# A change to a kernel

A Trainium2 kernel in raw Bass for eight cores. Each change is traced through the code before it is run; then its result is given, and at the end why.

## The inputs

From the reference program:

~~~python
kernel_name = 'mk_decoder_preln_d1_seqx_r8_8889a7'
~~~

The reference program's inputs, by name, type and shape, before any split over the cores:

~~~text
x: float32 [8, 256, 256]
ctx_2048: float32 [8, 1601, 256]
L0_attn_Wq: float32 [256, 2048]
L0_attn_Wk: float32 [256, 512]
L0_attn_Wv: float32 [256, 512]
L0_attn_Wo: float32 [2048, 256]
L0_xattn_q_w: float32 [256, 256]
L0_xattn_q_b: float32 [256]
L0_xattn_k_w: float32 [256, 256]
L0_xattn_k_b: float32 [256]
L0_xattn_v_w: float32 [256, 256]
L0_xattn_v_b: float32 [256]
L0_xattn_k_img_w: float32 [256, 256]
L0_xattn_k_img_b: float32 [256]
L0_xattn_v_img_w: float32 [256, 256]
L0_xattn_v_img_b: float32 [256]
L0_xattn_o_w: float32 [256, 256]
L0_xattn_o_b: float32 [256]
L0_xattn_norm_q_w: float32 [256]
L0_xattn_norm_k_w: float32 [256]
L0_xattn_norm_k_img_w: float32 [256]
L0_ffn_Wr: float32 [256, 8]
L0_ffn_Wg: float32 [8, 256, 256]
L0_ffn_Wu: float32 [8, 256, 256]
L0_ffn_Wd: float32 [8, 256, 256]
~~~

## The kernel

This version passes the check below. Parts that the changes do not touch are left out, as marked.

~~~python
import concourse.bass as bass
from concourse import mybir
from contextlib import ExitStack
F32 = mybir.dt.float32
BF16 = mybir.dt.bfloat16
F32R = mybir.dt.float32r
I32 = mybir.dt.int32
ALU = mybir.AluOpType
ACT = mybir.ActivationFunctionType
X_AXIS = mybir.AxisListType.X
P = 128
CORES, S, D = 8, 256, 256
NT = S // P
FT = D // P
LN_EPS, RMS_EPS = 1e-5, 1e-6
HQ, HKV, HD, WIN = 16, 4, 128, 64
NBLK = S // WIN
NSTEP = NBLK * 2
P_RING = 4
NH, XD = 16, 16
N_TXT, N_IMG = 1344, 257
NKEY = N_TXT + N_IMG
KT_TILES = -(-NKEY // P)
LAST = NKEY - (KT_TILES - 1) * P
MIX = N_TXT // P
HALF = N_TXT - MIX * P
NG = 4
GH = NH // NG
PHASES = [(g, qt) for qt in range(NT) for g in range(NG)]
NPH = len(PHASES)
NPAIR = NPH // 2
PSTEPS = -(-KT_TILES // 2)
XSTEP = NPH * PSTEPS
PARTS = [(0, 0), (1, 0), (2, 0), (0, 1), (1, 1), (0, 2), (1, 2)]
QSLOT = [(0, 3), (3, 5), (5, 7)]
NPART = len(PARTS)
KROWS = XD * NPART
XROWS = KROWS + 2
TOPROW = XD * (NPART - 1)
MAXN = N_TXT // 3
MAX_CHUNKS = [(0, MAXN), (MAXN, MAXN), (2 * MAXN, MAXN), (N_TXT, N_IMG)]
NCHK = len(MAX_CHUNKS)
NO_SCORE = -3e38
XP_RING = 3
KW_RING = 3
CHUNKS = [(0, 2), (2, 4), (4, 6), (6, 8), (8, 10), (10, 11), (11, 13)]
NCH = len(CHUNKS)
SPLIT = range(1, 5)
KEARLY = 3
NORM_BATCHES = [(0, 6), (6, 13)]
VW = XD + 1
E, F = 8, 256
W_OWN = 4
W_RAW = 2
NEWTON = 3
def kinds_of(t):
    return [(0, 0, P)] if t < MIX else [(0, 0, HALF), (1, HALF, P)] if t == MIX else [(1, 0, key_count(t))]
def chunk_of(t):
    return next((j, t - t0) for j, (t0, t1) in enumerate(CHUNKS) if t0 <= t < t1)
def v_slots(t):
    return (t,) if t < MIX else (MIX, MIX + 1) if t == MIX else (t + 1,)
def key_count(t):
    return LAST if t == KT_TILES - 1 else P
def chunk_keys(j):
    return CHUNKS[j][0] * P, min(CHUNKS[j][1] * P, NKEY)
def key_kinds(j):
    k0, k1 = chunk_keys(j)
    return [(w, max(k0, a), min(k1, b)) for w, a, b in ((0, 0, N_TXT), (1, N_TXT, NKEY)) if max(k0, a) < min(k1, b)]
EARLY = 3
def maxima(ph):
    return [("mx", ph, h, c) for h in range(GH) for c in range(NCHK)]
def step_tiles(s):
    i = s % PSTEPS
    return range(2 * i, min(2 * i + 2, KT_TILES))
FRONT = [(("aq", 0), 0), (("aq", 1), 1), (("ak", 2), 1), (("ak", 3), 2), (("vt", 0), 1), (("vt", 1), 0),
         (("aq", 2), 1), (("aq", 3), 2), (("aq", 4), 1), (("kind",), 0), (("aq", 5), 1), (("aq", 6), 0), (("aq", 7), 0)]
class Context:
    def __init__(self):
        self.made, self.squared = 0, 0
        self.after = [(6, g) for g in ([("kr", 0)], [], [("sc", 0)], [("kt", 0), ("sc", 1), ("ks", 0)],
                                       [("kp", 0), ("kt", 1), ("sc", 2), ("ks", 1)], [("kp", 1), ("kt", 2), ("ks", 2)])]
        self.after += [(13, g) for g in ([("kr", 1), ("kp", 2), ("ka",)], [], [("sc", 3)], [("kt", 3), ("sc", 4)],
                                         [("ks", 3), ("kt", 4), ("sc", 5)], [("ks", 4), ("kt", 5), ("kp", 3), ("sc", 6)],
                                         [("ks", 5), ("kt", 6), ("kp", 4)], [("ks", 6), ("kp", 5)],
                                         [("kp", 6), ("krow",)] + [("kd", g) for g in range(NG)])]
    def product(self, ahead=True):
        t = self.made
        self.made += 1
        j, i = chunk_of(t)
        last = t + 1 == CHUNKS[j][1]
        return [("kv", t)] + self.squares(t) + ([("ct", j + 2)] if ahead and last and j + 2 < NCH else [])
    def squares(self, until):
        out = [("sq", t) for t in range(self.squared, until)]
        self.squared = until
        return out
    def next(self):
        if not self.after or self.after[0][0] > self.made:
            return []
        need, group = self.after.pop(0)
        return (self.squares(need) if self.squared < need else []) + group
def schedule():
    context = Context()
    two = context.product() + context.product(ahead=False)
    ev = [("ln",), ("ct", 0)] + [e for e in two if e[0] == "kv"] + [("xs",), ("xt",)] + [e for e in two if e[0] == "sq"]
# ... lines 105 to 110 left out
    def some(n):
        return [early.pop(0) for _ in range(min(n, len(early)))]
    half = NSTEP // 2
# ... lines 114 to 144 left out
    for at, steps in ((31, [("atr", 0)]), (32, [("oproj", 0), ("ln3", 0)]), (35, [("ln3a", 0)]), (37, [("cT", 0)])):
        end[at] += steps
    for e, at in ((0, 12), (1, 19), (2, 26), (3, 38), (4, 43), (5, 48)):
        end[at] += [("ws", e), ("wd", e + W_RAW)]
    end[48] += [("wr",)]
    for s in range(XSTEP):
        ev += [("st", s)] + mid[s]
        if s:
            ev += [("pv", s - 1)]
        if s and s % (2 * PSTEPS) == 0:
            ev += [("oev", s // (2 * PSTEPS) - 1)]
        ev += end[s]
    ev += [("pv", XSTEP - 1), ("oev", NPAIR - 1), ("warm", 0, 3), ("otr", NPAIR - 1), ("warm", 0, 6), ("atr", 1), ("warm", 0, 2),
           ("oproj", 1), ("warm", 0, 18), ("ln3", 1), ("cT", 1), ("warm", 0, 3)]
    ev += [("gu", 0), ("router",), ("hi", 0), ("gates",)]
    for e in range(1, E - 1):
        ev += [("gu", e)] + ([("dn", e - 1)] if e < E - 2 else []) + [("hi", e)] + ([("ws", e + W_OWN + 1)] if e <= 2 else [])
    ev += [("gu", E - 1), ("dn", E - 3), ("hi", E - 1), ("dn", E - 2)] + [("dl", t) for t in range(NT)]
    return ev
SCHEDULE = schedule()
MISC1 = dict.fromkeys(("ct", "kv", "kt", "xT", "q", "qx", "mx"), (6, 7))
MISC3 = dict.fromkeys(("mx", "mpost", "xT", "q", "qx", "otr", "atr", "oproj", "cT"), (4, 5, 7))
BANKS = [MISC1 | dict.fromkeys(("xt", "ak", "aq", "vt", "v"), (4, 5)) | {"s": (0, 1), "t": (2, 3)},
         dict.fromkeys(("xT", "q", "qx"), (6,)) | {"v": (4, 7), "o": (5,), "s": (0, 1), "t": (2, 3), "mx": (0, 1, 2, 3)},
         MISC3 | {"st": (0, 2), "gu": (0, 2), "router": (7,), "dn": (4, 5), "dl": (5, 0)}]
O_BANK = 6
def bank_uses():
    used, turn, place, stretch, before = [0] * 8, {}, {}, 0, None
    for e in SCHEDULE:
        if e[0] == ("o", "mred")[min(stretch, 1)] and stretch < 2:
            stretch, turn = stretch + 1, {}
            before = list(used)
        e = e[:2] if e[0] == "o" else e
        banks = BANKS[stretch].get(e[0])
        if banks and e not in place:
            k = turn.get(banks, 0)
            turn[banks] = k + 1
            b = banks[k % len(banks)]
            place[e] = (b, used[b])
            used[b] += 1
    return place, before
PLACE, USED_BEFORE = bank_uses()
def decoder_layer(nc, a, out):
    ctx = ExitStack()
    with ctx:
        def sb(name, shape, dt=F32, stack=ctx):
            return stack.enter_context(nc.sbuf_tensor(name, shape, dt))
        def sem(name):
            return ctx.enter_context(nc.semaphore(name))
        X = sb("X", [P, NT, D])
        ident = sb("ident", [P, P])
# ... lines 196 to 211 left out
        w3p = []
# ... lines 213 to 215 left out
        KS = [m[:, :].bitcast(BF16).rearrange("p (g h n) -> p g h n", g=2, h=4) for m in (ks01_made, ks23_wq)]
        QS = sb("QS", [P, NG, 4, S], BF16)
# ... lines 218 to 229 left out
        with ExitStack() as sa:
            XT = sb("XT", [P, FT, S], stack=sa)
# ... lines 232 to 238 left out
            XN = made[:, at[5]:at[5] + NT * D].rearrange("p (t n) -> p t n", t=NT)
# ... lines 240 to 244 left out
            VT = wv_vt[:, FT * HKV * HD:].rearrange("p (h n) -> p h n", h=HKV)
            kw = wv_vt[:, 0:KW_RING * FT * 2 * P].rearrange("p (r f n) -> p r f n", r=KW_RING, f=FT)
            wo = sb("wo", [P, HQ, D], stack=sa)
            QT = sb("QT", [P, NBLK, HQ, WIN], stack=sa)
            KT = sb("KT", [P, HKV, S], stack=sa)
            V = sb("V", [P, 3, HKV * HD], stack=sa)
            PA = sb("PA", [P, P_RING, 512], stack=sa)
            PT = sb("PT", [P, 2, 512], stack=sa)
# ... lines 253 to 255 left out
            OT = sb("OT", [P, HQ, S], stack=sa)
# ... lines 257 to 262 left out
            ctxk = sb("ctxk", [P, KT_TILES, D], stack=sa)
            kindf = QS[0:2, :, :, :].rearrange("p g h n -> p (g h n)").bitcast(F32)[:, 0:NKEY]
            kind = qparts[0:2, :, :, :].rearrange("p u h n -> p (u h n)")[:, 0:NKEY]
            sumsq = sb("sumsq", [P, KT_TILES], stack=sa)
            k_rstd = sb("k_rstd", [P, KT_TILES], stack=sa)
        with ExitStack() as sc:
            attnT = sb("attnT", [P, FT, S], stack=sc)
            XN3 = sb("XN3", [P, NT, D], stack=sc)
            XT3 = sb("XT3", [P, 2, FT, S], F32R, stack=sc)
            silu = sb("silu", [P, 2, FT * S], stack=sc)
            hf = sb("hf", [P, 2, FT * S], stack=sc)
            hT = sb("hT", [P, 2, 2, FT, S], F32R, stack=sc)
            PX = sb("PX", [P, XP_RING, 2, 512], stack=sc)
            Osb = sb("Osb", [P, 2, S], stack=sc)
            attn = sb("attn", [P, NT, D], stack=sc)
            oinv = sb("oinv", [P, 2, 2, 4], stack=sc)
            otmp = sb("otmp", [P, 2, 64], stack=sc)
            wr = sb("wr", [P, FT, E], stack=sc)
            wrp = sb("wrp", [P, 2, FT, E], F32R, stack=sc)
            tri = sb("tri", [P, E, E], stack=sc)
            w3 = sb("w3", [P, W_RAW, 3, FT, F], stack=sc)
            w3p = [sb(f"w3p{k}", [P, 2, 3, FT, F], F32R, stack=sc) for k in range(W_OWN)] + w3p
            logit = sb("logit", [P, NT, E], stack=sc)
            prob = sb("prob", [P, NT, E], stack=sc)
            beats = sb("beats", [P, NT, E, E], stack=sc)
            ties = sb("ties", [P, NT, E, E], stack=sc)
            rank = sb("rank", [P, NT, E], stack=sc)
            gate = sb("gate", [P, NT, E], stack=sc)
            top = sb("top", [P, NT], stack=sc)
            topsum = sb("topsum", [P, NT], stack=sc)
        psum = ctx.enter_context(nc.psum_tensor("psum", [P, 8, 512], F32))
        bank = [psum[:, b, :] for b in range(8)]
        bank_full = [sem(f"bank_full{b}") for b in range(8)]
        bank_free = [sem(f"bank_free{b}") for b in range(8)]
        chain, pool_chain = sem("chain"), sem("pool_chain")
        load_x, load_ident, load_mask = sem("load_x"), sem("load_ident"), sem("load_mask")
        load_k, load_v, load_o = sem("load_k"), sem("load_v"), sem("load_o")
        load_q = [sem(f"load_q{q}") for q in range(4)]
        load_kind, load_norm, load_xq, load_xo = sem("load_kind"), sem("load_norm"), sem("load_xq"), sem("load_xo")
        load_xkv = [sem("load_xkv_txt"), sem("load_xkv_img")]
        load_kvb = [sem("load_kvb_txt"), sem("load_kvb_img")]
        exp_first = sem("exp_first")
        xkv_hi, xkv_lo, ctx_hi = sem("xkv_hi"), sem("xkv_lo"), sem("ctx_hi")
        ctx_loaded = [sem(f"ctx_loaded{i}") for i in range(4)]
        const_ready = sem("const_ready")
        sums_cleared = sem("sums_cleared")
        v_init = sem("v_init")
        kind_cast, kind_rows = sem("kind_cast"), sem("kind_rows")
        xn_ready = sem("xn_ready")
        a_negmax, a_norm = sem("a_negmax"), sem("a_norm")
        sq_done, k_root, k_scaled = sem("sq_done"), sem("k_root"), sem("k_scaled")
        k_first, k_second, k_split = sem("k_first"), sem("k_second"), sem("k_split")
        ks_loaded = [sem(f"ks_loaded{g}") for g in range(NG)]
        b_xn, x_biased = sem("b_xn"), sem("x_biased")
# ... lines 317 to 323 left out
        w_hi, w_late, w_lo = sem("w_hi"), sem("w_late"), sem("w_lo")
        c_xn, c_xhi, c_shift, c_exp = sem("c_xn"), sem("c_xhi"), sem("c_shift"), sem("c_exp")
        c_silu, c_hhi, c_hlo = sem("c_silu"), sem("c_hhi"), sem("c_hlo")
        stored = sem("stored")
        block = ctx.enter_context(nc.Block())
        def wait_full(eng, *e):
            b, n = PLACE[e]
            eng.wait_ge(bank_full[b], n + 1)
        def wait_read(eng, *e):
            b, n = PLACE[e]
            eng.wait_ge(bank_free[b], n + 1)
        def wait_all_read(eng, steps):
            last = {}
            for e in steps:
                b, n = PLACE[e]
                last[b] = max(last.get(b, 0), n + 1)
            for b, n in sorted(last.items()):
                eng.wait_ge(bank_free[b], n)
        def link_on(eng, semaphore):
            count = [0]
            def link(ins):
                count[0] += 1
                ins.then_inc(semaphore, 1)
                eng.wait_ge(semaphore, count[0])
            return link
        @block.sync
        def _(sp):
            def load_heads(w, n, h0, h1, done):
                sp.dma_start(w[:, :, h0 * HD:h1 * HD],
                             a[n][:, h0 * HD:h1 * HD].rearrange("(f p) n -> p f n", p=P)).then_inc(done, 16)
            def wt(name):
                return a[name].rearrange("(f p) n -> p f n", p=P)
            c_ = a["ctx"]
            def load_text(t0, t1, done):
                sp.dma_start(ctxk[:, t0:t1, :], c_[N_IMG + t0 * P:N_IMG + t1 * P, :].rearrange("(t p) d -> p t d", p=P)).then_inc(done, 16)
            def load_kv(i, s):
                sp.dma_start(xkv_w[i][:, :, 0:D], wt(f"wT_k{s}")).then_inc(load_xkv[i], 16)
                sp.dma_start(xkv_w[i][:, :, D:2 * D], wt(f"wT_v{s}")).then_inc(load_xkv[i], 16)
            def load_kv_bias(i, s):
                sp.dma_start(xkv_b[i][:, 0:D], a[f"L0_xattn_k{s}_b"].partition_broadcast(P)).then_inc(load_kvb[i], 16)
                sp.dma_start(xkv_b[i][:, D:2 * D], a[f"L0_xattn_v{s}_b"].partition_broadcast(P)).then_inc(load_kvb[i], 16)
            def kind_row(half):
                sp.dma_start(KS[half][KROWS:XROWS, :, :, :].rearrange("p g h n -> p (g h) n"),
                             kind.unsqueeze(1).to_broadcast([2, NH // 2, NKEY])).then_inc(kind_rows, 16)
            def key_copies(g, k0, k1):
                half, r = divmod(g, 2)
                for i, (pk, _) in enumerate(PARTS):
                    sp.dma_start(KS[half][XD * i:XD * (i + 1), r, :, k0:k1], kp[64 * r:64 * r + 64, pk, half, k0:k1]).then_inc(ks_loaded[g], 16)
            load_text(0, 2, ctx_loaded[0])
            sp.dma_start(ident[:, :], a["c_ident"]).then_inc(load_ident, 16)
            load_kv(0, "")
            sp.dma_start(X[:, :, :], a["x"].rearrange("(t p) d -> p t d", p=P)).then_inc(load_x, 16)
# ... lines 376 to 402 left out
            for e in SCHEDULE:
# ... lines 404 to 422 left out
                elif kind_ == "wd":
# ... lines 424 to 428 left out
                    if ex >= W_RAW:
                        sp.wait_ge(w_lo, ex - W_RAW + 1)
                    for j, n in enumerate(("L0_ffn_Wg", "L0_ffn_Wu", "L0_ffn_Wd")):
                        sp.dma_start(w3[:, ex % W_RAW, j, :, :], a[n][ex].rearrange("(f p) n -> p f n", p=P)).then_inc(load_w[ex % W_RAW], 16)
            for t in range(NT):
                wait_read(sp, "dl", t)
                sp.dma_start(out[t * P:(t + 1) * P, :], X[:, t, :]).then_inc(stored, 16)
            sp.wait_ge(stored, 16 * NT)
        @block.tensor
        def _(pe):
            def product(dst, stationary, moving, first, last):
                for k, (s_, m_) in enumerate(((0, 0), (0, 1), (1, 0))):
                    mm = pe.matmul(dst, stationary(s_), moving(m_), start=first and k == 0, stop=last and k == 2)
                return mm
            def project(dst, w, head):
                for f in range(FT):
                    mm = pe.matmul(dst, w[:, f, head * HD:(head + 1) * HD], XT[:, f, :], start=(f == 0), stop=(f == FT - 1))
                return mm
            pe.wait_ge(load_ident, 16)
            OBv = bank[O_BANK].rearrange("p (k q) -> p k q", k=2)
            for e in SCHEDULE:
                kind_, arg = e[0], e[1:]
                e = e[:2] if kind_ == "o" else e
                if e in PLACE:
                    b, n = PLACE[e]
                    if n:
                        pe.wait_ge(bank_free[b], n)
                    dst, done = bank[b], bank_full[b]
                if kind_ == "warm":
                    b, n = arg
                    wait_read(pe, "st", XSTEP - 2)
                    for k in range(n):
                        pe.matmul(bank[b], identb[:, :], identb[:, :].unsqueeze(1).to_broadcast([P, 4, P]), start=True, stop=True)
                elif kind_ == "xt":
                    pe.wait_ge(xn_ready, 1)
                    for f in range(FT):
                        for u in range(NT):
                            mm = pe.transpose(dst[:, f * S + u * P:f * S + (u + 1) * P], XN[:, u, f * P:(f + 1) * P], ident[:, :])
                    mm.then_inc(done, 1)
                elif kind_ == "ak":
                    k = arg[0]
                    if k == 0:
                        wait_read(pe, "xt")
# ... lines 472 to 601 left out
                elif kind_ == "st":
                    s = arg[0]
                    g, qt = PHASES[s // PSTEPS]
                    if s < 2:
                        pe.wait_ge(bank_free[b + 1], USED_BEFORE[b + 1])
                    if s == 0:
                        pe.wait_ge(kind_rows, 32)
# ... lines 609 to 616 left out
                elif kind_ == "pv":
# ... lines 618 to 620 left out
                    if s == 0:
                        pe.wait_ge(bank_free[O_BANK], USED_BEFORE[O_BANK])
                        wait_all_read(pe, [("kv", k) for k in range(KT_TILES)])
                    if s and s % (2 * PSTEPS) == 0:
                        pe.wait_ge(o_evac, ph // 2)
                    wait_read(pe, "st", s)
                    for k, t in enumerate(step_tiles(s)):
                        kn = key_count(t)
# ... lines 629 to 641 left out
                elif kind_ == "atr":
                    u = arg[0]
                    wait_all_read(pe, [("otr", 2 * u), ("otr", 2 * u + 1)])
                    for f in range(FT):
                        mm = pe.transpose(dst[:, f * P:(f + 1) * P], attn[:, u, f * P:(f + 1) * P], ident[:, :])
                    mm.then_inc(done, 1)
                elif kind_ == "oproj":
                    u = arg[0]
                    pe.wait_ge(load_xo, 32)
                    wait_read(pe, "atr", u)
                    for f in range(FT):
                        mm = pe.matmul(dst[:, 0:D], attnT[:, f, u * P:(u + 1) * P], xo_w[:, f, :], start=(f == 0), stop=(f == FT - 1))
                    mm.then_inc(done, 1)
                elif kind_ == "cT":
                    u = arg[0]
                    pe.wait_ge(c_xn, u + 1)
                    for f in range(FT):
                        mm = pe.transpose(dst[:, f * P:(f + 1) * P], XN3[:, u, f * P:(f + 1) * P], ident[:, :])
                    mm.then_inc(done, 1)
                elif kind_ == "router":
                    pe.wait_ge(wr_split, 2)
                    for t in range(NT):
                        for f in range(FT):
                            mm = product(dst[:, t * E:(t + 1) * E], lambda p: XT3[:, p, f, t * P:(t + 1) * P],
                                         lambda p: wrp[:, p, f, :], f == 0, f == FT - 1)
                    mm.then_inc(done, 1)
                elif kind_ == "gu":
                    ex = arg[0]
                    if ex == 0:
                        wait_all_read(pe, [("cT", u) for u in range(NT)])
                    pe.wait_ge(w_lo, ex + 1)
                    for j in range(2):
                        for m in range(FT):
                            for f in range(FT):
                                mm = product(bank[b + j][:, m * S:(m + 1) * S], lambda p: w3p[ex][:, p, j, f, m * P:(m + 1) * P],
                                             lambda p: XT3[:, p, f, :], f == 0, f == FT - 1)
                    mm.then_inc(done, 1)
                elif kind_ == "dn":
                    ex = arg[0]
                    pe.wait_ge(c_hlo, ex + 1)
                    for t in range(NT):
                        for m in range(FT):
                            mm = product(dst[:, t * D:(t + 1) * D], lambda p: hT[:, ex % 2, p, m, t * P:(t + 1) * P],
                                         lambda p: w3p[ex][:, p, 2, m, :], m == 0, m == FT - 1)
                    mm.then_inc(done, 1)
                elif kind_ == "dl":
                    t, ex = arg[0], E - 1
                    pe.wait_ge(c_hlo, ex + 1)
                    for m in range(FT):
                        mm = product(dst[:, 0:D], lambda p: hT[:, ex % 2, p, m, t * P:(t + 1) * P],
                                     lambda p: w3p[ex][:, p, 2, m, :], m == 0, m == FT - 1)
                    mm.then_inc(done, 1)
        @block.scalar
        def _(act):
            act.wait_ge(sums_cleared, 2)
            act.activation(sumsq[:, 0:1], sumsq[:, 0:1], ACT.Exp).then_inc(exp_first, 1)
            act.wait_ge(exp_first, 1)
            for e in SCHEDULE:
                kind_, arg = e[0], e[1:]
                if e in PLACE:
# ... lines 702 to 704 left out
                if kind_ == "xt":
                    wait_full(act, *e)
                    act.activation(XT[:, :, :], src_f, ACT.Copy).then_inc(done, 1)
                elif kind_ == "kind":
                    act.wait_ge(load_kind, 16)
                    act.activation(kind, kindf, ACT.Copy).then_inc(kind_cast, 1)
                elif kind_ == "aq":
                    k = arg[0]
                    wait_full(act, *e)
                    act.activation(QT[:, :, 2 * k:2 * k + 2, :].rearrange("p b h q -> p h b q"),
                                   src.rearrange("p (h b q) -> p h b q", h=2, b=NBLK), ACT.Copy).then_inc(done, 1)
                elif kind_ == "e":
                    i = arg[0]
# ... lines 718 to 722 left out
                    for q in range(4):
                        ins = act.activation(PA[:, i % P_RING, q * P:(q + 1) * P], src[:, q * P:(q + 1) * P], ACT.Exp,
                                             bias=negmax[:, i % P_RING, q:q + 1], scale=1.0 / HD,
                                             accum_out=rowsum[:, i % P_RING, q:q + 1])
                    ins.then_inc(done, 1)
                elif kind_ == "t":
                    i = arg[0]
                    wait_full(act, *e)
                    if i >= 2:
                        wait_full(act, "v", i - 2)
                    act.activation(PT[:, i % 2, :], src, ACT.Copy).then_inc(done, 1)
                elif kind_ == "ct":
                    k0, k1 = chunk_keys(arg[0])
                    wait_full(act, *e)
                    if arg[0] in SPLIT:
                        act.activation(ctx_hl[:, arg[0] % 2, 0, :, :], src_f, ACT.Copy).then_inc(ctx_hi, 1)
                    else:
                        act.activation(ctxT[:, arg[0] % 2, :, 0:k1 - k0], src_f[:, :, 0:k1 - k0], ACT.Copy).then_inc(done, 1)
                elif kind_ == "xs":
                    act.wait_ge(load_xkv[0], 32)
                    act.activation(xkv_hl[:, 0, :, :], xkv_w[0], ACT.Copy).then_inc(xkv_hi, 1)
                elif kind_ == "sq":
                    t = arg[0]
# ... lines 746 to 750 left out
                elif kind_ == "kt":
# ... lines 752 to 756 left out
                    for w, s0, s1 in key_kinds(j):
                        for f in range(FT):
                            part = src_f[:, f, s0 - k0:s1 - k0]
                            ins = act.activation(kp[:, 0, f, s0:s1], part, ACT.Copy, scale=norm_k[:, w, f:f + 1])
                    ins.then_inc(k_first, 1)
                elif kind_ == "kp":
                    j = arg[0]
                    k0, k1 = chunk_keys(j)
                    wait_read(act, "kt", j)
                    act.activation(kp[:, 1, :, k0:k1], kw[:, j % KW_RING, :, 0:k1 - k0], ACT.Copy).then_inc(k_second, 1)
                elif kind_ == "xT":
                    u = arg[0]
                    wait_full(act, *e)
                    act.activation(xT[:, :, u * P:(u + 1) * P], src[:, 0:D].rearrange("p (f n) -> p f n", f=FT), ACT.Copy).then_inc(done, 1)
                elif kind_ == "qsq":
                    u = arg[0]
# ... lines 773 to 778 left out
                elif kind_ == "qc":
# ... lines 780 to 782 left out
                    act.activation(qpart[:, u, :, s0 + 1:s1, :],
                                   qpart[:, u, :, s0:s0 + 1, :].to_broadcast([P, NH, s1 - s0 - 1, XD]), ACT.Copy).then_inc(q_copied, 1)
                elif kind_ == "qx":
                    u, g = arg
                    wait_full(act, *e)
                    act.activation(QS[0:KROWS, g, :, u * P:(u + 1) * P], src[0:KROWS, :].rearrange("p (h n) -> p h n", h=4),
                                   ACT.Copy).then_inc(done, 1)
                elif kind_ == "mpost":
                    g, qt = PHASES[arg[0]]
                    wait_full(act, *e)
                    act.activation(QS[TOPROW:XROWS, g, :, qt * P:(qt + 1) * P], src[TOPROW:XROWS, :].rearrange("p (h n) -> p h n", h=GH),
                                   ACT.Copy).then_inc(done, 1)
                elif kind_ == "st":
                    s = arg[0]
# ... lines 797 to 801 left out
                elif kind_ == "oev":
                    o = arg[0]
                    act.wait_ge(pv_done, 2 * PSTEPS * (o + 1))
                    if o:
                        wait_full(act, "otr", o - 1)
                    act.activation(Osb[:, :, :], bank[O_BANK].rearrange("p (k q) -> p k q", k=2), ACT.Copy).then_inc(o_evac, 1)
                elif kind_ == "atr":
                    wait_full(act, *e)
                    act.activation(attnT[:, :, arg[0] * P:(arg[0] + 1) * P], src[:, 0:D].rearrange("p (f n) -> p f n", f=FT), ACT.Copy).then_inc(done, 1)
                elif kind_ == "wr":
                    act.wait_ge(load_r, 32)
                    act.activation(wrp[:, 0, :, :], wr[:, :, :], ACT.Copy).then_inc(wr_split, 1)
                elif kind_ == "ws" and arg[0] >= W_OWN + 2:
                    ex = arg[0]
                    act.wait_ge(load_w[ex % W_RAW], 48 * (ex // W_RAW + 1))
                    wait_full(act, "st", XSTEP - 1)
                    act.activation(w3p[ex][:, 0, :, :, :], w3[:, ex % W_RAW, :, :, :], ACT.Copy).then_inc(w_late, 1)
                elif kind_ == "cT":
                    wait_full(act, *e)
                    act.activation(XT3[:, 0, :, arg[0] * P:(arg[0] + 1) * P], src[:, 0:D].rearrange("p (f n) -> p f n", f=FT), ACT.Copy).then_inc(c_xhi, 1)
                elif kind_ == "router":
                    act.wait_ge(c_shift, 1)
                    act.activation(prob[:, :, :], logit[:, :, :], ACT.Exp).then_inc(c_exp, 1)
                elif kind_ == "gu":
                    ex = arg[0]
                    wait_full(act, *e)
                    act.activation(silu[:, ex % 2, :], bank[b], ACT.Silu).then_inc(c_silu, 1)
                elif kind_ == "hi":
                    ex = arg[0]
                    wait_read(act, "gu", ex)
                    if ex >= 2:
                        wait_full(act, "dn", ex - 2)
                    act.activation(hT[:, ex % 2, 0, :, :], hf[:, ex % 2, :].rearrange("p (m n) -> p m n", m=FT), ACT.Copy).then_inc(c_hhi, 1)
        @block.vector
        def _(dve):
            link = link_on(dve, chain)
            def inverse_root(src, scale, eps, n, result):
                v, t, y = newton_v[:, 0:n], newton_t[:, 0:n], newton_y[:, 0:n].bitcast(F32)
                half = newton_h[:, 0:n]
                dve.tensor_scalar(half, src, -0.5 * scale, -0.5 * eps, ALU.mult, ALU.add)
                link(dve.tensor_scalar(v, src, scale, eps, ALU.mult, ALU.add))
                link(dve.tensor_scalar(newton_y[:, 0:n], v.bitcast(I32), -0.5, float(0x5F3759DF), ALU.mult, ALU.add))
                for k in range(NEWTON):
                    if n <= 2:
                        for c in range(n):
# ... lines 847 to 854 left out
            def layer_norm(tiles, dst):
                t0, t1 = tiles[0], tiles[-1] + 1
                for t in tiles:
                    ins = dve.bn_stats(stats[:, t, :], X[:, t, :])
                link(ins)
                for t in tiles:
                    ins = dve.bn_aggr(meanvar[:, t, :], stats[:, t, :])
                link(ins)
                inverse_root(meanvar[:, t0:t1, 1], 1.0, LN_EPS, len(tiles), rstd[:, t0:t1])
                for t in tiles:
                    ins = dve.tensor_scalar(dst[:, t, :], X[:, t, :], meanvar[:, t, 0:1], rstd[:, t:t + 1], ALU.subtract, ALU.mult)
                return ins
# ... lines 867 to 869 left out
            for e in SCHEDULE:
# ... lines 871 to 882 left out
                elif kind_ == "vt":
# ... lines 884 to 886 left out
                    dve.tensor_copy(V[:, t, :], src)
                    dve.tensor_copy(V[lo:hi, 2, :], src[lo:hi, :]).then_inc(done, 1)
                elif kind_ == "s":
                    r = arg[0] % P_RING
                    wait_full(dve, *e)
                    link(dve.tensor_reduce(rowmax[:, r, :], src.rearrange("p (q k) -> p q k", q=4), X_AXIS, ALU.max))
                    dve.tensor_scalar(negmax[:, r, :], rowmax[:, r, :], -1.0 / HD, None, ALU.mult).then_inc(a_negmax, 1)
                elif kind_ == "n":
                    r = arg[0] % P_RING
                    wait_read(dve, "s", arg[0])
                    link(dve.reciprocal(rowinv[:, r, :], rowsum[:, r, :]))
                    pv = PA[:, r, :].rearrange("p (q k) -> p q k", q=4)
                    dve.tensor_tensor(pv, pv, rowinv[:, r, :].unsqueeze(2).to_broadcast([P, 4, P]), ALU.mult).then_inc(a_norm, 1)
                elif kind_ == "vc":
                    blk, j = divmod(arg[0], 2)
# ... lines 902 to 913 left out
                elif kind_ == "ct" and arg[0] in SPLIT:
                    j = arg[0]
                    dve.wait_ge(ctx_hi, j - SPLIT[0] + 1)
                    dve.tensor_tensor(ctx_hl[:, j % 2, 1, :, :], src.rearrange("p (f n) -> p f n", f=FT), ctx_hl[:, j % 2, 0, :, :].bitcast(F32),
                                      ALU.subtract).then_inc(done, 1)
                elif kind_ == "kv":
                    t = arg[0]
# ... lines 921 to 960 left out
                elif kind_ == "q":
# ... lines 962 to 964 left out
                    dve.scalar_tensor_tensor(out=qraw[:, u, :], in0=src[:, 0:D], scalar=rstd[:, u:u + 1], in1=xq_b[:, :],
                                             op0=ALU.mult, op1=ALU.add).then_inc(done, 1)
                elif kind_ == "qr":
                    u = arg[0]
# ... lines 969 to 980 left out
                    dve.wait_ge(q_parts, 3 * u + 2)
                    dve.tensor_tensor(part[2], res, part[1], ALU.subtract).then_inc(q_parts, 1)
                elif kind_ == "mx":
                    ph, h, c = arg
# ... lines 985 to 993 left out
                elif kind_ == "otr":
# ... lines 995 to 999 left out
                    for kd in range(2):
                        ins = dve.tensor_tensor(scaled[kd], ov[:, kd, :, :, 0:XD], oinv[:, kd, :, :].unsqueeze(3).to_broadcast([P, 2, 4, XD]), ALU.mult)
                    ins.then_inc(o_scaled, 1)
                    dve.wait_ge(o_scaled, arg[0] + 1)
                    dve.tensor_tensor(attn[:, qt, P * half:P * (half + 1)].rearrange("p (g h d) -> p g h d", g=2, h=4), scaled[1], scaled[0],
# ... lines 1005 to 1010 left out
                elif kind_ == "ln3":
                    u = arg[0]
                    wait_read(dve, "oproj", u)
                    if u:
                        layer_norm([u], XN3).then_inc(c_xn, 1)
# ... lines 1016 to 1018 left out
                elif kind_ == "ln3a":
                    u = arg[0]
                    dve.wait_ge(c_root, 1)
                    dve.tensor_scalar(XN3[:, u, :], X[:, u, :], meanvar[:, u, 0:1], rstd[:, u:u + 1], ALU.subtract, ALU.mult).then_inc(c_xn, 1)
                elif kind_ == "cT":
                    u = arg[0]
                    dve.wait_ge(c_xhi, u + 1)
                    dve.tensor_tensor(XT3[:, 1, :, u * P:(u + 1) * P], src[:, 0:D].rearrange("p (f n) -> p f n", f=FT),
                                      XT3[:, 0, :, u * P:(u + 1) * P].bitcast(F32), ALU.subtract).then_inc(done, 1)
                elif kind_ == "router":
                    wait_full(dve, *e)
                    lv = src[:, 0:NT * E].rearrange("p (t e) -> p t e", e=E)
                    link(dve.tensor_reduce(top[:, :], lv, X_AXIS, ALU.max))
                    dve.tensor_tensor(logit[:, :, :], lv, top[:, :].unsqueeze(2).to_broadcast([P, NT, E]), ALU.subtract).then_inc(c_shift, 1)
                elif kind_ == "gates":
                    dve.wait_ge(c_exp, 1)
# ... lines 1035 to 1037 left out
                    dve.tensor_tensor(beats[:, :, :, :], pj, pi, ALU.is_gt)
                    link(dve.tensor_tensor(ties[:, :, :, :], pj, pi, ALU.is_equal))
                    link(dve.tensor_tensor(ties[:, :, :, :], ties[:, :, :, :], tri[:, :, :].unsqueeze(1).to_broadcast([P, NT, E, E]), ALU.mult))
                    link(dve.tensor_tensor(beats[:, :, :, :], beats[:, :, :, :], ties[:, :, :, :], ALU.add))
                    link(dve.tensor_reduce(rank[:, :, :], beats[:, :, :, :], X_AXIS, ALU.add))
                    link(dve.scalar_tensor_tensor(out=gate[:, :, :], in0=rank[:, :, :], scalar=1.5, in1=prob[:, :, :],
                                                  op0=ALU.is_lt, op1=ALU.mult))
                    link(dve.tensor_reduce(topsum[:, :], gate[:, :, :], X_AXIS, ALU.add))
                    link(dve.reciprocal(top[:, :], topsum[:, :]))
                    link(dve.tensor_tensor(gate[:, :, :], gate[:, :, :], top[:, :].unsqueeze(2).to_broadcast([P, NT, E]), ALU.mult))
                elif kind_ == "gu":
                    ex = arg[0]
                    dve.wait_ge(c_silu, ex + 1)
                    if ex >= 2:
                        dve.wait_ge(c_hlo, ex - 1)
                    dve.tensor_tensor(hf[:, ex % 2, :], silu[:, ex % 2, :], bank[b + 1], ALU.mult).then_inc(done, 1)
                elif kind_ == "hi":
                    ex = arg[0]
                    dve.wait_ge(c_hhi, ex + 1)
                    dve.tensor_tensor(hT[:, ex % 2, 1, :, :], hf[:, ex % 2, :].rearrange("p (m n) -> p m n", m=FT),
                                      hT[:, ex % 2, 0, :, :].bitcast(F32), ALU.subtract).then_inc(c_hlo, 1)
                elif kind_ == "dn":
                    ex = arg[0]
                    wait_full(dve, *e)
                    if ex:
                        wait_read(dve, "dn", ex - 1)
                    for t in range(NT):
                        ins = dve.scalar_tensor_tensor(out=X[:, t, :], in0=src[:, t * D:(t + 1) * D], scalar=gate[:, t, ex:ex + 1],
                                                       in1=X[:, t, :], op0=ALU.mult, op1=ALU.add)
                    ins.then_inc(done, 1)
                elif kind_ == "dl":
                    t = arg[0]
                    wait_full(dve, *e)
                    wait_read(dve, "dn", E - 2)
                    dve.scalar_tensor_tensor(out=X[:, t, :], in0=src[:, 0:D], scalar=gate[:, t, E - 1:E], in1=X[:, t, :],
                                             op0=ALU.mult, op1=ALU.add).then_inc(done, 1)
        @block.gpsimd
        def _(pool):
            link = link_on(pool, pool_chain)
            def inverse_root(src, scale, eps, y):
                n = y.shape[1]
                v, t = (k[:, 0:n] for k in pool_newton)
                link(pool.tensor_scalar(v, src, scale, eps, ALU.mult, ALU.add))
                link(pool.tensor_tensor(y, v, minus_half[:, 0:n], ALU.pow))
                link(pool.tensor_tensor(t, y, y, ALU.mult))
                link(pool.tensor_tensor(t, t, v, ALU.mult))
                link(pool.tensor_scalar(t, t, -0.5, 1.5, ALU.mult, ALU.add))
                return pool.tensor_tensor(y, y, t, ALU.mult)
# ... lines 1086 to 1091 left out
            pool.wait_ge(xkv_hi, 1)
            pool.tensor_tensor(xkv_hl[:, 1, :, :], xkv_w[0], xkv_hl[:, 0, :, :].bitcast(F32), ALU.subtract).then_inc(xkv_lo, 1)
            pool.wait_ge(load_ident, 16)
            pool.wait_ge(load_mask, 16)
            pool.tensor_copy(identb[:, :], ident[:, :])
            for m in range(4):
                ins = pool.tensor_copy(mask[:, :, m, :], maskf[:, :, :])
            ins.then_inc(const_ready, 1)
            for e in SCHEDULE:
                kind_, arg = e[0], e[1:]
# ... lines 1102 to 1113 left out
                elif kind_ == "kp":
                    j = arg[0]
                    k0, k1 = chunk_keys(j)
                    pool.wait_ge(k_second, j + 1)
                    pool.tensor_tensor(kp[:, 2, :, k0:k1], kw[:, j % KW_RING, :, 0:k1 - k0], kp[:, 1, :, k0:k1], ALU.subtract).then_inc(k_split, 1)
                elif kind_ == "xb":
                    u = arg[0]
# ... lines 1121 to 1126 left out
                elif kind_ == "wr":
                    pool.wait_ge(wr_split, 1)
                    pool.tensor_tensor(wrp[:, 1, :, :], wr[:, :, :], wrp[:, 0, :, :].bitcast(F32), ALU.subtract).then_inc(wr_split, 1)
                elif kind_ == "ws":
                    ex = arg[0]
                    if ex == 0:
                        pool.wait_ge(q_parts, 3 * NT)
                    if ex < W_OWN + 2:
                        pool.wait_ge(load_w[ex % W_RAW], 48 * (ex // W_RAW + 1))
                        if ex >= W_OWN:
                            wait_full(pool, "st", XSTEP - 2 * PSTEPS - 1)
                        pool.tensor_copy(w3p[ex][:, 0, :, :, :], w3[:, ex % W_RAW, :, :, :]).then_inc(w_hi, 1)
                        pool.wait_ge(w_hi, ex + 1)
                    else:
                        pool.wait_ge(w_late, ex - W_OWN - 1)
                    for j in range(3):
                        for f in (range(FT) if ex >= W_OWN + 2 else [slice(0, FT)]):
# ... lines 1144 to 1146 left out
def kernel(**inputs):
# ... lines 1148 to 1150 left out
    def constants():
        r = _np.arange(P)[:, None] % WIN
        k = _np.arange(P)[None, :]
        own = (k < WIN) & (k <= r)
        std = (k >= r + 1) & (k <= r + WIN)
        swap = ((k < WIN) & (k <= r)) | ((k >= WIN) & (k - WIN >= r + 1))
        mask = _np.stack([_np.where(m, 0.0, -1e30) for m in (own, std, swap)], 1).astype(_np.float32)
        tri = _np.broadcast_to(_np.tril(_np.ones((E, E), _np.float32), -1), (P, E, E))
        kinds = _np.zeros((2, NKEY), _np.float32)
        kinds[0, :N_TXT] = 1.0
        kinds[1, N_TXT:] = 1.0
        return {"c_ident": _np.eye(P, dtype=_np.float32), "c_mask": mask, "c_tri": _np.ascontiguousarray(tri), "c_kind": kinds}
# ... lines 1163 to 1176 left out
    aps = {n[3:]: nc.dram_tensor(n, v.shape, mybir.dt.from_np(v.dtype), kind="ExternalInput").ap() for n, v in in_maps[0].items()}
    out = nc.dram_tensor("out_x", (S, D), F32, kind="ExternalOutput").ap()
# ... lines 1179 to 1182 left out
~~~

## The check

Each version is built for the chip and then run in the instruction-level simulator with its race detector on. The run must end, and the outputs must be finite and agree with the reference within bounds. A version can fail by a data race, a semaphore race, a deadlock, NaN or inf, wrong values, a read of memory that it has not written, or a refusal by the build. The simulator fills memory that was never written with NaN and refuses most reads of bytes that still belong to an earlier tile.

## Change 1, to the kernel above

~~~diff
--- before.py
+++ after.py
@@ -51,6 +51,7 @@
 VW = XD + 1
 E, F = 8, 256
 W_OWN = 4
+NSEP = 4
 W_RAW = 2
 NEWTON = 3
 def kinds_of(t):
@@ -154,27 +155,28 @@
         if s and s % (2 * PSTEPS) == 0:
             ev += [("oev", s // (2 * PSTEPS) - 1)]
         ev += end[s]
-    ev += [("pv", XSTEP - 1), ("oev", NPAIR - 1), ("warm", 0, 3), ("otr", NPAIR - 1), ("warm", 0, 6), ("atr", 1), ("warm", 0, 2),
-           ("oproj", 1), ("warm", 0, 18), ("ln3", 1), ("cT", 1), ("warm", 0, 3)]
-    ev += [("gu", 0), ("router",), ("hi", 0), ("gates",)]
-    for e in range(1, E - 1):
-        ev += [("gu", e)] + ([("dn", e - 1)] if e < E - 2 else []) + [("hi", e)] + ([("ws", e + W_OWN + 1)] if e <= 2 else [])
-    ev += [("gu", E - 1), ("dn", E - 3), ("hi", E - 1), ("dn", E - 2)] + [("dl", t) for t in range(NT)]
+    first, second = [("gs", 0, 0, i) for i in range(4)], [("gs", 1, 0, i) for i in range(4)]
+    ev += [("pv", XSTEP - 1), ("oev", NPAIR - 1), first[0], ("otr", NPAIR - 1), first[1], ("warm", O_BANK, 2), ("atr", 1), first[2],
+           ("oproj", 1), first[3]] + second + [("ln3", 1), ("gh", 0, 0), ("cT", 1), ("gh", 1, 0), ("warm", O_BANK, 3)]
+    ev += [("gs", 0, 1, i) for i in range(4)] + [("gh", 0, 1), ("router",), ("gs", 1, 1, 0), ("gs", 1, 1, 1), ("hs", 0), ("hi", 0), ("gates",),
+                                                 ("gs", 1, 1, 2), ("gs", 1, 1, 3), ("gh", 1, 1), ("hs", 1), ("hi", 1), ("ws", 6)]
+    ev += [("gu", 4), ("dn", 0), ("hs", 2), ("hi", 2), ("dn", 1), ("hs", 3), ("hi", 3), ("ws", 7), ("gu", 5), ("dn", 2), ("hi", 4), ("dn", 3),
+           ("hi", 5), ("gu", 6), ("dn", 4), ("hi", 6), ("gu", 7), ("dn", 5), ("hi", 7), ("dn", 6)] + [("dl", t) for t in range(NT)]
     return ev
+O_BANK = 6
 SCHEDULE = schedule()
 MISC1 = dict.fromkeys(("ct", "kv", "kt", "xT", "q", "qx", "mx"), (6, 7))
 MISC3 = dict.fromkeys(("mx", "mpost", "xT", "q", "qx", "otr", "atr", "oproj", "cT"), (4, 5, 7))
 BANKS = [MISC1 | dict.fromkeys(("xt", "ak", "aq", "vt", "v"), (4, 5)) | {"s": (0, 1), "t": (2, 3)},
          dict.fromkeys(("xT", "q", "qx"), (6,)) | {"v": (4, 7), "o": (5,), "s": (0, 1), "t": (2, 3), "mx": (0, 1, 2, 3)},
-         MISC3 | {"st": (0, 2), "gu": (0, 2), "router": (7,), "dn": (4, 5), "dl": (5, 0)}]
-O_BANK = 6
+         MISC3 | {"st": (0, 2), "gu": (0, 2), "gs": (0, 2), "hs": (6, 7), "router": (7,), "dn": (4, 5), "dl": (5, 0)}]
 def bank_uses():
     used, turn, place, stretch, before = [0] * 8, {}, {}, 0, None
     for e in SCHEDULE:
         if e[0] == ("o", "mred")[min(stretch, 1)] and stretch < 2:
             stretch, turn = stretch + 1, {}
             before = list(used)
-        e = e[:2] if e[0] == "o" else e
+        e = e[:{"o": 2, "gs": 3}.get(e[0], len(e))]
         banks = BANKS[stretch].get(e[0])
         if banks and e not in place:
             k = turn.get(banks, 0)
@@ -272,6 +274,7 @@
             silu = sb("silu", [P, 2, FT * S], stack=sc)
             hf = sb("hf", [P, 2, FT * S], stack=sc)
             hT = sb("hT", [P, 2, 2, FT, S], F32R, stack=sc)
+            hs = sb("hs", [P, NSEP, NT, F], stack=sc)
             PX = sb("PX", [P, XP_RING, 2, 512], stack=sc)
             Osb = sb("Osb", [P, 2, S], stack=sc)
             attn = sb("attn", [P, NT, D], stack=sc)
@@ -301,7 +304,7 @@
         load_kind, load_norm, load_xq, load_xo = sem("load_kind"), sem("load_norm"), sem("load_xq"), sem("load_xo")
         load_xkv = [sem("load_xkv_txt"), sem("load_xkv_img")]
         load_kvb = [sem("load_kvb_txt"), sem("load_kvb_img")]
-        exp_first = sem("exp_first")
+        exp_first, s_silu = sem("exp_first"), sem("s_silu")
         xkv_hi, xkv_lo, ctx_hi = sem("xkv_hi"), sem("xkv_lo"), sem("ctx_hi")
         ctx_loaded = [sem(f"ctx_loaded{i}") for i in range(4)]
         const_ready = sem("const_ready")
@@ -448,7 +451,7 @@
             OBv = bank[O_BANK].rearrange("p (k q) -> p k q", k=2)
             for e in SCHEDULE:
                 kind_, arg = e[0], e[1:]
-                e = e[:2] if kind_ == "o" else e
+                e = e[:{"o": 2, "gs": 3}.get(kind_, len(e))]
                 if e in PLACE:
                     b, n = PLACE[e]
                     if n:
@@ -456,7 +459,6 @@
                     dst, done = bank[b], bank_full[b]
                 if kind_ == "warm":
                     b, n = arg
-                    wait_read(pe, "st", XSTEP - 2)
                     for k in range(n):
                         pe.matmul(bank[b], identb[:, :], identb[:, :].unsqueeze(1).to_broadcast([P, 4, P]), start=True, stop=True)
                 elif kind_ == "xt":
@@ -665,10 +667,23 @@
                             mm = product(dst[:, t * E:(t + 1) * E], lambda p: XT3[:, p, f, t * P:(t + 1) * P],
                                          lambda p: wrp[:, p, f, :], f == 0, f == FT - 1)
                     mm.then_inc(done, 1)
+                elif kind_ == "gs":
+                    t, (half, f) = arg[1], divmod(arg[2], FT)
+                    ex = 2 * arg[0] + half
+                    wait_read(pe, "cT", t)
+                    pe.wait_ge(w_lo, ex + 1)
+                    mm = product(bank[b + half], lambda p: XT3[:, p, f, t * P:(t + 1) * P], lambda p: w3p[ex][:, p, 0:2, f, :], f == 0, f == FT - 1)
+                    if arg[2] == 2 * FT - 1:
+                        mm.then_inc(done, 1)
+                elif kind_ == "hs":
+                    ex = arg[0]
+                    wait_all_read(pe, [("gs", ex // 2, t) for t in range(NT)])
+                    for m in range(FT):
+                        for t in range(NT):
+                            mm = pe.transpose(dst[:, m * S + t * P:m * S + (t + 1) * P], hs[:, ex, t, m * P:(m + 1) * P], ident[:, :])
+                    mm.then_inc(done, 1)
                 elif kind_ == "gu":
                     ex = arg[0]
-                    if ex == 0:
-                        wait_all_read(pe, [("cT", u) for u in range(NT)])
                     pe.wait_ge(w_lo, ex + 1)
                     for j in range(2):
                         for m in range(FT):
@@ -678,7 +693,10 @@
                     mm.then_inc(done, 1)
                 elif kind_ == "dn":
                     ex = arg[0]
-                    pe.wait_ge(c_hlo, ex + 1)
+                    if ex < NSEP:
+                        wait_read(pe, "hs", ex)
+                    else:
+                        pe.wait_ge(c_hlo, ex - NSEP + 1)
                     for t in range(NT):
                         for m in range(FT):
                             mm = product(dst[:, t * D:(t + 1) * D], lambda p: hT[:, ex % 2, p, m, t * P:(t + 1) * P],
@@ -686,7 +704,7 @@
                     mm.then_inc(done, 1)
                 elif kind_ == "dl":
                     t, ex = arg[0], E - 1
-                    pe.wait_ge(c_hlo, ex + 1)
+                    pe.wait_ge(c_hlo, ex - NSEP + 1)
                     for m in range(FT):
                         mm = product(dst[:, 0:D], lambda p: hT[:, ex % 2, p, m, t * P:(t + 1) * P],
                                      lambda p: w3p[ex][:, p, 2, m, :], m == 0, m == FT - 1)
@@ -826,12 +844,24 @@
                     ex = arg[0]
                     wait_full(act, *e)
                     act.activation(silu[:, ex % 2, :], bank[b], ACT.Silu).then_inc(c_silu, 1)
+                elif kind_ == "gh":
+                    k, t = arg
+                    b, n = PLACE["gs", k, t]
+                    wait_full(act, "gs", k, t)
+                    for half in range(2):
+                        ins = act.activation(hs[:, 2 * k + half, t, :], bank[b + half][:, 0:F], ACT.Silu)
+                    ins.then_inc(s_silu, 1)
                 elif kind_ == "hi":
                     ex = arg[0]
-                    wait_read(act, "gu", ex)
+                    if ex < NSEP:
+                        wait_full(act, "hs", ex)
+                        h = bank[PLACE["hs", ex][0]]
+                    else:
+                        wait_read(act, "gu", ex)
+                        h = hf[:, ex % 2, :]
                     if ex >= 2:
                         wait_full(act, "dn", ex - 2)
-                    act.activation(hT[:, ex % 2, 0, :, :], hf[:, ex % 2, :].rearrange("p (m n) -> p m n", m=FT), ACT.Copy).then_inc(c_hhi, 1)
+                    act.activation(hT[:, ex % 2, 0, :, :], h.rearrange("p (m n) -> p m n", m=FT), ACT.Copy).then_inc(c_hhi, 1)
         @block.vector
         def _(dve):
             link = link_on(dve, chain)
@@ -1047,10 +1077,23 @@
                     link(dve.tensor_tensor(gate[:, :, :], gate[:, :, :], top[:, :].unsqueeze(2).to_broadcast([P, NT, E]), ALU.mult))
                 elif kind_ == "gu":
                     ex = arg[0]
-                    dve.wait_ge(c_silu, ex + 1)
-                    if ex >= 2:
-                        dve.wait_ge(c_hlo, ex - 1)
+                    dve.wait_ge(c_silu, ex - NSEP + 1)
+                    if ex >= NSEP + 2:
+                        dve.wait_ge(c_hlo, ex - NSEP - 1)
                     dve.tensor_tensor(hf[:, ex % 2, :], silu[:, ex % 2, :], bank[b + 1], ALU.mult).then_inc(done, 1)
+                elif kind_ == "gh":
+                    k, t = arg
+                    b, n = PLACE["gs", k, t]
+                    dve.wait_ge(s_silu, 2 * t + k + 1)
+                    for half in range(2):
+                        ins = dve.tensor_tensor(hs[:, 2 * k + half, t, :], hs[:, 2 * k + half, t, :], bank[b + half][:, F:2 * F], ALU.mult)
+                    ins.then_inc(bank_free[b], 1)
+                elif kind_ == "hi" and arg[0] < NSEP:
+                    ex = arg[0]
+                    b, n = PLACE["hs", ex]
+                    dve.wait_ge(c_hhi, ex + 1)
+                    dve.tensor_tensor(hT[:, ex % 2, 1, :, :], bank[b].rearrange("p (m n) -> p m n", m=FT),
+                                      hT[:, ex % 2, 0, :, :].bitcast(F32), ALU.subtract).then_inc(bank_free[b], 1)
                 elif kind_ == "hi":
                     ex = arg[0]
                     dve.wait_ge(c_hhi, ex + 1)
~~~

### Trace

1. The diff, in its order.
 - `NSEP = 4` is added.
 - The schedule tail is rewritten with `gs`, `gh` and `hs` events. `gu` remains only for experts 4 to 7, and the `warm` events move from bank 0 to bank 6.
 - `O_BANK` moves above `SCHEDULE`.
 - `BANKS[2]` gains `"gs": (0, 2)` and `"hs": (6, 7)`. The place key is cut to three items for `gs`.
 - SBUF gains `hs`, [P, 4, 2, 256] fp32, in the `sc` scope. Semaphore `s_silu` is new.
 - PE: `warm` loses its wait, `gs` and `hs` branches are added, `gu` loses its `cT` wait, and `dn`/`dl` waits are rebased.
 - ACT: `gh` is new, and `hi` reads PSUM for experts 0 to 3.
 - DVE: `gu` counts are rebased, `gh` and an early `hi` branch are new.

2. `O_BANK` is needed by `schedule()` at its call. It is now assigned on the line before `SCHEDULE = schedule()`, so the name exists.

3. Places of `gs`. `NKEY` = 1601, `KT_TILES` = 13, `PSTEPS` = 7, `XSTEP` = 56. The tuple (0, 2) has had 56 turns from `st`, so `gs(0,0)` gets bank 0, `gs(1,0)` bank 2, `gs(0,1)` bank 0 and `gs(1,1)` bank 2. `gu` 4 to 7 get 0, 2, 0, 2. Each use also covers bank b+1. `gs(0,0)` waits for the read of `st` 54, which is the last user of banks 0 and 1.

4. The `gs` product. `divmod(arg[2], FT)` gives (0,0), (0,1), (1,0), (1,1), and `start` holds only at f = 0, k = 0. The moving operand [P, 2, 256] gives 512 columns, one bank. Its 3-D form against a 2-D destination resembles the [P, 4, P] operand that `warm` already passes. The stationary operand is 128 token columns of `XT3`, and `wait_read(pe, "cT", t)` covers both its parts, since DVE increments after `c_xhi`.

5. Do the `s_silu` counts match? ACT meets `gh` as (0,0), (1,0), (0,1), (1,1) and reaches 1, 2, 3, 4. DVE waits for `2 * t + k + 1` = 1, 2, 3, 4 in the same order. DVE touches each bank after ACT has left it and then increments `bank_free[b]`, which the next `gs` or `gu` on that bank waits for.

6. Is bank 6 safe for `warm` and `hs` 0? The last `oev` reads it on ACT. The `otr` of the last pair reads `Osb` and stands before the first `warm` on PE; its wait is in a left-out line. The count for `hs` 0 is `used[6]`, all from earlier stretches, and `pe.wait_ge(bank_free[O_BANK], USED_BEFORE[O_BANK])` in the passing code reached that same value. `hs` 0 therefore passes its free wait.

7. Rebased counts. `c_hlo` is now incremented only for experts 4 and up: `dn` 4 waits for 1, `dl` for 4, and `gu` 6 on DVE for 1, which means `hi` 4 has read `hf` slot 0. `c_silu` for `gu` 4 is 1. `c_hhi` still counts every expert from 0, and both `hi` branches wait for `ex + 1`. These agree.

8. Space. `hs` adds 8 KiB per partition to `sc` and shifts the later tensors, `PX`, `w3` and `w3p` 0 to 3 among them, over other bytes of the closed `sa` scope. The layout of `sa` and some waits that guard the first weight loads are left out, so neither a sum nor the overlaps can be settled here.

9. Places of `hs`. The tuple (6, 7) is used by nothing else in the last stretch, so `hs` 0 goes to bank 6, `hs` 1 to 7, `hs` 2 to 6 and `hs` 3 to 7. `"router": (7,)` comes before `hs` 0 in the schedule. Let `router` have place (7, r). Then `used[7]` becomes r + 1, and `hs` 1 gets (7, r + 1).

10. Who frees bank 7 after `router`? On PE, `hs` 1 is in `PLACE`, so `pe.wait_ge(bank_free[b], n)` waits for `bank_free[7]` ≥ r + 1. That needs all r earlier uses and the `router` use to be freed. The DVE `router` branch is printed whole: `link(dve.tensor_reduce(top...))`, whose link increments `chain`, then `dve.tensor_tensor(logit...).then_inc(c_shift, 1)`. Neither increments `done`. The ACT `router` branch increments `c_exp` only and reads SBUF.

11. Could another line supply it? In `gates`, three lines between the `c_exp` wait and the first `is_gt` are left out; they must define `pj` and `pi`. The printed `gates` instructions after them increment only `chain`. Before the change no event on bank 7 followed `router`: `gu` used 0 and 2, `dn` 4 and 5, `dl` 5 and 0. The passing version therefore had no reader of that count, so the missing increment was harmless there. The diff adds `bank_free` increments only in `gh` and the early `hi`.

12. Could `hs` 1's own release help? It is in DVE `hi` 1, which waits for `c_hhi` ≥ 2. ACT gives that only after `wait_full(act, "hs", 1)`, which needs PE's `hs` 1 to finish. `hs` 3 would release bank 7 later still. With earlier uses freed once each, as every earlier bank-7 wait assumes, the count stays at r.

13. State at the stop. PE has issued `router`, `gs(1,1)` and `hs` 0, and stands before `hs` 1. ACT finishes `hi` 0 and `gh(1,1)` and stands in `hi` 1 at bank 7's full count. DVE finishes `gates` and `gh(1,1)` and stands at `c_hhi` ≥ 2. Nothing reaches `gu` 4 or `dl`, so SP waits for the `dl` reads for ever.

14. Weighing. The stop at `hs` 1 does not depend on timing: a use count includes `router`, and no printed line releases it. The shifted overlaps of step 8 are only a possible earlier race and have no printed evidence. The `gs`, `gh` and rebased `hi` counts close. The forecast is that the run hangs with PE waiting on `bank_free[7]`.

Verdict before the run: it deadlocks (chance of passing: 4 in 100).

### Result

The version deadlocked.

~~~text
DeadlockException: Deadlock detected!
simulate(): machine quiescent with 23 timeline(s) still parked — deadlock:
  core 0 I-186: parked on SemWait { wait: SyncWait { sync_type: semaphore, id: 113, ant_name: Some("bank_free5"), wait_mode: sem_ge_imm, wait_value: Some(61), wait_reg: None }, receive_overhead_ns: 0 }
  core 0 I-2197: parked on SemWait { wait: SyncWait { sync_type: semaphore, id: 115, ant_name: Some("bank_free7"), wait_mode: sem_ge_imm, wait_value: Some(62), wait_reg: None }, receive_overhead_ns: 12 }
  core 0 I-2872: parked on SemWait { wait: SyncWait { sync_type: semaphore, id: 107, ant_name: Some("bank_full7"), wait_mode: sem_ge_imm, wait_value: Some(63), wait_reg: None }, receive_overhead_ns: 8 }
  core 0 I-3570: parked on SemWait { wait: SyncWait { sync_type: semaphore, id: 189, ant_name: Some("c_hhi"), wait_mode: sem_ge_imm, wait_value: Some(2), wait_reg: None }, receive_overhead_ns: 7 }
  core 0 I-3790: parked on SemWait { wait: SyncWait { sync_type: semaphore, id: 182, ant_name: Some("w_late"), wait_mode: sem_ge_imm, wait_value: Some(1), wait_reg: None }, receive_overhead_ns: 35 }
[cut]
~~~

## Trying a fix

Step 10 found it: `hs` 1 has place (7, 62), so PE parks at `bank_free7` for 62; `router`, place (7, 61), never frees bank 7. The `bank_full7` 63 and `c_hhi` 2 waits follow. The router's last DVE read of the bank must increment `done`, and ACT can wait on that.

~~~diff
--- before.py
+++ after.py
@@ -839,5 +839,5 @@
                     act.activation(XT3[:, 0, :, arg[0] * P:(arg[0] + 1) * P], src[:, 0:D].rearrange("p (f n) -> p f n", f=FT), ACT.Copy).then_inc(c_xhi, 1)
                 elif kind_ == "router":
-                    act.wait_ge(c_shift, 1)
+                    wait_read(act, *e)
                     act.activation(prob[:, :, :], logit[:, :, :], ACT.Exp).then_inc(c_exp, 1)
                 elif kind_ == "gu":
@@ -1060,5 +1060,5 @@
                     lv = src[:, 0:NT * E].rearrange("p (t e) -> p t e", e=E)
                     link(dve.tensor_reduce(top[:, :], lv, X_AXIS, ALU.max))
-                    dve.tensor_tensor(logit[:, :, :], lv, top[:, :].unsqueeze(2).to_broadcast([P, NT, E]), ALU.subtract).then_inc(c_shift, 1)
+                    dve.tensor_tensor(logit[:, :, :], lv, top[:, :].unsqueeze(2).to_broadcast([P, NT, E]), ALU.subtract).then_inc(done, 1)
                 elif kind_ == "gates":
                     dve.wait_ge(c_exp, 1)
~~~

The subtraction is the last reader of the router's bank, so its increment brings `bank_free7` to 62 and opens `hs` 1. ACT waits for the same 62; the next increment comes only after PE's `hs` 1, which itself waits for 62, so it cannot race. The binding of `done` in the left-out DVE head is likely the one that `dn` uses. The later counts close on paper; an overlap of shifted SBUF tensors or a fault after `hs` 1 remains the risk. Chance of passing: 85 in 100.

The patched version passed the check.

The run confirms that the router's release opens `hs` 1 and that the rest of the tail completes; the patched version was not run on a chip. The patch cures the fault and gives up no overlap: ACT still waits for the same DVE subtraction, now counted on bank 7. Both hunks ran together. The try's binding of `done` was a guess at left-out lines. `c_shift` stays declared, with no printed user.

## Why change 1 failed

The deciding rule comes from the code: `bank_uses` counts each new placed key as one use, so the four `gs` events of one key are a single use, and on PE the next user of that bank waits for one release per earlier use. Nothing followed `router` on bank 7 in the first kernel, so its missing release went unread. A chip would be harmed too: the Trainium skill's hang-debugging page lists unsatisfiable semaphore waits as a cause of hangs. Not run there.

The trace in hindsight. The forecast was right, and steps 9 to 12 decided it. Step 11 rested on three left-out lines of `gates`, and step 12 on earlier bank-7 releases in left-out branches; the results bear out both. Step 13 leaves out Pool, parked on `w_late`. Step 8's doubt about shifted tensors rested on left-out layout. The patched version keeps `hs` where the change put it and passes, so the check found no fault in that shift.

To carry over. When a change gives a PSUM bank a new user under per-use counting, check that the bank's previous user increments the free semaphore, since a last user may have omitted it unnoticed.
